# Gated cross-retention block followed by a routed mixture of experts

A Trainium2 kernel in raw Bass, and a series of changes to it. Each change is traced through the code, then its result is given.

The kernel handles 2048 tokens as 16 tiles of 128, taken in 8 units of 256 through the retention part and then as 23 slot tiles through the expert part. Each engine has its own instruction stream: the sync queue loads most inputs, the tensor engine transposes and multiplies into PSUM banks, the scalar and vector engines empty those banks, and the pool engine adds rotated parts and issues the indirect gathers and scatters. Buffers indexed by `r` or `j` come in pairs, and gathered rows use a ring of 12. Semaphores order everything across engines; the pool first raises every semaphore in `ring_counts` by `START` = 5, so that a wait for an earlier use of a buffer passes in the first rounds. On the vector engine `chain` makes a step wait for the one before it.

## The inputs

The reference program's inputs, by name, type and shape:

~~~text
x: float32 [32, 64, 128]
ctx_1024: float32 [32, 64, 128]
L0_xattn_W_Q: float32 [16, 128, 8]
L0_xattn_W_K: float32 [16, 128, 8]
L0_xattn_W_V: float32 [16, 128, 8]
L0_xattn_g_w: float32 [128, 128]
L0_xattn_g_b: float32 [128]
L0_xattn_out_w: float32 [128, 128]
L0_xattn_out_b: float32 [128]
L0_ffn_Wg: float32 [128, 8]
L0_ffn_bg: float32 [8]
L0_ffn_W1: float32 [8, 128, 512]
L0_ffn_b1: float32 [8, 512]
L0_ffn_W2: float32 [8, 512, 128]
L0_ffn_b2: float32 [8, 128]
~~~

## The kernel

This version passes the check below. Parts that the changes do not touch are left out, as marked.

~~~python
from contextlib import ExitStack
import numpy as np
import concourse.bass as bass
from concourse import mybir
F32 = mybir.dt.float32
BF16 = mybir.dt.bfloat16
I32 = mybir.dt.int32
ALU = mybir.AluOpType
ACT = mybir.ActivationFunctionType
AX = mybir.AxisListType
P = 128
BATCH, SEQ, D = 32, 64, 128
HEADS, HD = 16, 8
TOKENS = BATCH * SEQ
TILES = TOKENS // P
UNIT = 2 * P
UNITS = TOKENS // UNIT
UB = UNIT // SEQ
GROUPS = 4
GH = HEADS // GROUPS
Q = 32
QUARTER = TOKENS // 4
QT = TILES // 4
EXPERTS, HIDDEN = 8, 512
HC = HIDDEN // P
SLOT_TILES = TILES + EXPERTS - 1
ROW = 2 * D + 1
EPS = 1e-5
RING = 12
NO_TOKEN = 1 << 16
CONST_PARTS = [("ident", P), ("rotary", 4 * SEQ), ("causal", SEQ), ("head_in_group", GH),
# ... lines 32 to 38 left out
CONST_WIDTH = _at
EARLY_CONSTS = CONST_AT["head_mean"][0]
ATTN_WEIGHTS = ["q", "q_pair_swapped", "k", "k_pair_swapped", "v_transposed", "gate", "out"]
def build(nc, x, ctx, w_attn, g_b, out_b, w_gate, b_gate, w1, b1, w2, b2, consts, out):
    stack = ExitStack()
    with stack:
        def sb(name, shape, dt=F32):
            return stack.enter_context(nc.sbuf_tensor(name, shape, dt))
        def bank(name):
            return stack.enter_context(nc.psum_tensor(name, [P, 512], F32))
        def sem(name):
            return stack.enter_context(nc.semaphore(name))
        token_rows = nc.dram_tensor("token_rows", [TOKENS, ROW], F32, kind="Internal").ap()
        cst = sb("cst", [P, CONST_WIDTH])
        wat = sb("wat", [P, len(ATTN_WEIGHTS), P])
        w_v = sb("w_v", [P, P])
        warm = sb("warm", [P, 512], BF16)
        unused = sb("unused", [P, 4])
        gate_bias = sb("gate_bias", [P, 1])
        out_bias = sb("out_bias", [P, D])
        router_bias = sb("router_bias", [P, EXPERTS])
        router_w = sb("router_w", [P, Q])
        w1_all = sb("w1_all", [P, EXPERTS * HIDDEN])
        w2_all = sb("w2_all", [P, EXPERTS * HC * D])
# ... lines 63 to 67 left out
        mean_var = sb("mean_var", [P, TILES, 2])
        std = sb("std", [P, TILES])
        rstd = sb("rstd", [P, TILES])
        xn = [sb(f"xn{r}", [P, 2, D]) for r in range(2)]
# ... lines 72 to 141 left out
        def const(name, *dims):
            at, width = CONST_AT[name]
            part = cst[:, at:at + width]
            if dims:
                part = part.rearrange("p (a b) -> p a b", a=dims[0])
            return part
        consts_in, late_consts_in, attn_w_in, bias_in, expert_w_in = map(
            sem, ("consts_in", "late_consts_in", "attn_w_in", "bias_in", "expert_w_in"))
        x_in = [sem(f"x_in{c}") for c in range(4)]
        ctx_ld = [sem(f"ctx_ld{r}") for r in range(2)]
        zeroed, warm_zeroed = map(sem, ("zeroed", "warm_zeroed"))
        xb_done = sem("xb_done")
        dve_step = sem("dve_step")
# ... lines 155 to 169 left out
        chosen_done, ranks_done, lanes_done, inverse_done, indices_done = map(
            sem, ("chosen_done", "ranks_done", "lanes_done", "inverse_done", "indices_done"))
        rows_out, weights_out = map(sem, ("rows_out", "weights_out"))
        got = [sem(f"got{u}") for u in range(RING)]
        scattered = [sem(f"scattered{u}") for u in range(RING)]
        slotT_done, slotT_copied, w1_copied = map(sem, ("slotT_done", "slotT_copied", "w1_copied"))
        hidden_done, silu_done, y_done, y_biased, out_done = map(
            sem, ("hidden_done", "silu_done", "y_done", "y_biased", "out_done"))
        START = 4 + 1
        ring_counts = [xT_done, gv_done, scores_done, av_done, ret_done, sim_done, kg_done, qh_done,
                       slotT_copied, hidden_done, silu_done, y_done, y_biased]
        block = stack.enter_context(nc.Block())
        @block.sync
        def _(sp):
            x_tiles = x.rearrange("(t p) d -> p t d", p=P)
            ctx_units = ctx.rearrange("(m j p) d -> m p j d", p=P, j=2)
            def load_ctx(m, r):
                sp.wait_ge(xT_done, START + m - 1)
                sp.dma_start(ctx_in[r][:, :, :],
                             ctx_units[m] if isinstance(m, int)
                             else ctx_units[bass.ds(m, 1)].rearrange("m p j d -> (m p) j d")
                             ).then_inc(ctx_ld[r], 16)
            for c in range(4):
                sp.dma_start(x_all[:, QT * c:QT * c + QT, :], x_tiles[:, QT * c:QT * c + QT, :]).then_inc(x_in[c], 16)
                if c == 0:
                    load_ctx(0, 0)
                    sp.dma_start(wat[:, :, :], w_attn).then_inc(attn_w_in, 16)
            load_ctx(1, 1)
            sp.dma_start(cst[:, EARLY_CONSTS:CONST_WIDTH], consts[:, EARLY_CONSTS:CONST_WIDTH]).then_inc(late_consts_in, 16)
            for m in range(2, UNITS):
                load_ctx(m, m % 2)
            sp.dma_start(w1_all[:, :], w1).then_inc(expert_w_in, 16)
            sp.dma_start(w2_all[:, :], w2).then_inc(expert_w_in, 16)
            sp.dma_start(b1_all[:, :], b1).then_inc(expert_w_in, 16)
            sp.dma_start(b2_all[:, :], b2.partition_broadcast(P)).then_inc(expert_w_in, 16)
            row_tiles = token_rows.rearrange("(t p) r -> p t r", p=P)
            for c in range(4):
                sp.wait_ge(xn2_done, c + 1)
                sp.dma_start(row_tiles[:, QT * c:QT * c + QT, 0:2 * D], rows[:, QT * c:QT * c + QT, :]
                             ).then_inc(rows_out, 16)
            sp.wait_ge(weight_done, 1)
            with nc.allow_non_contiguous_dma(reason="one weight per token"):
                sp.dma_start(row_tiles[:, :, 2 * D:ROW], top_weight[:, :].unsqueeze(2)).then_inc(weights_out, 16)
        @block.gpsimd
        def _(pool):
            for count in ring_counts:
                pool.sem_inc(count, START)
            for r in range(2):
                pool.memset(k_groups[r][:, :, :], 0.0).then_inc(zeroed, 1)
                pool.memset(v_batches[r][:, :, :, :], 0.0).then_inc(zeroed, 1)
            def add_k(m, r):
                pool.wait_ge(k_rotated, m + 1)
                pool.wait_ge(kg_done, START + m - 1)
                pool.tensor_tensor(k_sum[r][:, :], k_parts[:, 0, :], k_parts[:, 1, :], ALU.add).then_inc(k_summed, 1)
            add_k(0, 0)
            pool.wait_ge(bias_in, 64)
            for c in range(4):
                pool.wait_ge(x_in[c], 16)
                tiles = slice(QT * c, QT * c + QT)
                pool.tensor_tensor(x_plus_b[:, tiles, :], x_all[:, tiles, :],
                                   out_bias[:, :].unsqueeze(1).broadcast_to([P, QT, D]), ALU.add).then_inc(xb_done, 1)
                if c == 0:
                    add_k(1, 1)
            with pool.Fori(0, (UNITS - 2) // 2) as n:
                for r in range(2):
                    add_k(2 * n + 2 + r, r)
            for c in range(4):
                cols = slice(QUARTER * c, QUARTER * c + QUARTER)
                pool.wait_ge(ret_done, START + QT * (c + 1))
                pool.wait_ge(gv_copied, 2 * (c + 1))
                pool.tensor_tensor(ret_gate[:, cols], retT[:, cols], gateT[:, cols], ALU.mult).then_inc(ret_gated, 1)
            last_row = pool.to_reg(TOKENS - 1)
            pool.wait_ge(indices_done, 1)
            pool.wait_ge(rows_out, 64)
            pool.wait_ge(weights_out, 16)
            def gather(i):
                u = i % RING
                if i >= RING:
                    pool.wait_ge(scattered[u], 16 * (i // RING))
                pool.indirect_dma_start(out=got_rows[u][:, :], out_offset=None, in_=token_rows[:, :],
                                        in_offset=bass.IndirectOffsetOnAxis(ap=indices[:, 0, i:i + 1], axis=0),
                                        bounds_check=last_row, oob_is_err=False).then_inc(got[u], 16)
            def scatter(i):
                pool.wait_ge(out_done, i + 1)
                pool.indirect_dma_start(out=out[:, :],
                                        out_offset=bass.IndirectOffsetOnAxis(ap=indices[:, 1, i:i + 1], axis=0),
                                        in_=got_rows[i % RING][:, 0:D], in_offset=None,
                                        bounds_check=last_row, oob_is_err=False).then_inc(scattered[i % RING], 16)
            AHEAD = RING - 2
            for i in range(AHEAD):
                gather(i)
            for i in range(SLOT_TILES):
                if i + AHEAD < SLOT_TILES:
                    gather(i + AHEAD)
                scatter(i)
            for u in range(RING):
                pool.wait_ge(scattered[u], 16 * len(range(u, SLOT_TILES, RING)))
        @block.scalar
        def _(act):
            act.dma_start(cst[:, 0:EARLY_CONSTS], consts[:, 0:EARLY_CONSTS]).then_inc(consts_in, 16)
            act.wait_ge(warm_zeroed, 1)
            nc.scalar.activation(unused[:, 0:1], warm[:, 0:1], ACT.Sqrt)
            act.dma_start(gate_bias[:, :], g_b).then_inc(bias_in, 16)
            def roots(tiles, step):
                act.wait_ge(var_done, step)
                nc.scalar.activation(std[:, tiles], rstd[:, tiles], ACT.Sqrt).then_inc(std_done, 1)
            roots(slice(0, QT), 1)
            act.dma_start(out_bias[:, :], out_b.partition_broadcast(P)).then_inc(bias_in, 16)
            act.dma_start(router_bias[:, :], b_gate.partition_broadcast(P)).then_inc(bias_in, 16)
            act.dma_start(router_w[:, :], w_gate).then_inc(bias_in, 16)
            act.wait_ge(wv_done, 1)
            nc.scalar.activation(w_v[:, :], bank_gv[:, 0:P], ACT.Copy).then_inc(wv_copied, 1)
            act.wait_ge(bias_in, 64)
            act.wait_ge(consts_in, 16)
            act.wait_ge(zeroed, 4)
            head_mask = const("head_in_group")
            def copy_transposed(m, r):
                act.wait_ge(xT_done, START + m + 1)
                act.wait_ge(gv_done, START + m - 1)
                nc.scalar.activation(xcT[r][:, :], bank_t[:, :], ACT.Copy).then_inc(xcT_done, 1)
            def split_q(m, r):
                act.wait_ge(q_summed, m + 1)
                act.wait_ge(scores_done, START + 4 * (m - 1))
                for h in range(GH):
                    last = nc.scalar.activation(q_heads[r][:, :, h, :], q_sum[r][:, :].rearrange("p (b i) -> p b i", b=UB),
                                                ACT.Copy, scale=head_mask[:, h:h + 1])
                last.then_inc(qh_done, 1)
            def split_k(m, r):
                act.wait_ge(k_summed, m + 1)
                act.wait_ge(scores_done, START + 4 * (m - 1))
                for g in range(GROUPS):
                    last = nc.scalar.activation(k_groups[r][Q * g:Q * g + Q, g, :], k_sum[r][Q * g:Q * g + Q, :], ACT.Copy)
                last.then_inc(kg_done, 1)
            def gate_and_values(m, r):
                act.wait_ge(gv_done, START + m + 1)
                act.wait_ge(av_done, START + 2 * (m - 1))
                nc.scalar.activation(gateT[:, bass.ds(m * UNIT, UNIT)], bank_gv[:, 0:UNIT], ACT.Silu,
                                     bias=gate_bias[:, 0:1])
                values = bank_gv[:, UNIT:2 * UNIT].rearrange("p (j f) -> p j f", j=2)
                nc.scalar.activation(v_batches[r][0:64, :, 0, :], values[0:64], ACT.Copy)
                nc.scalar.activation(v_batches[r][64:128, :, 1, :], values[64:128], ACT.Copy).then_inc(gv_copied, 1)
            def first_head(m, j):
                tile = 2 * m + j
                act.wait_ge(av_done, START + tile + 1)
                act.wait_ge(ret_done, START + tile)
                nc.scalar.activation(ret_sum[j][:, 0, :].rearrange("p (b i) -> p b i", b=2),
                                     bank_o[j][:, :].rearrange("p (b h i) -> p b h i", b=2, h=GH)[:, :, 0, :],
                                     ACT.Copy, scale=head_mask[:, 0:1]).then_inc(head0_done, 1)
            def unit(m, r, more=True):
                if more:
                    copy_transposed(m + 1, 1 - r)
                first_head(m, 0)
                if more:
                    split_q(m + 1, 1 - r)
                    split_k(m + 1, 1 - r)
                    gate_and_values(m + 1, 1 - r)
                first_head(m, 1)
            copy_transposed(0, 0)
            roots(slice(QT, TILES), 2)
            nc.scalar.activation(unused[:, 1:2], warm[:, 0:1], ACT.Silu)
            split_q(0, 0)
            gate_and_values(0, 0)
            with act.Fori(0, (UNITS - 2) // 2) as n:
                for r in range(2):
                    unit(2 * n + r, r)
            unit(UNITS - 2, 0)
            unit(UNITS - 1, 1, more=False)
            for c in range(4):
                cols = slice(QUARTER * c, QUARTER * c + QUARTER)
                act.wait_ge(ret_done, START + QT * (c + 1))
                act.wait_ge(xb_done, c + 1)
                nc.scalar.activation(squares[:, cols], retT[:, cols], ACT.Square).then_inc(squared, 1)
            act.wait_ge(hvar_eps, 1)
            nc.scalar.activation(head_std[:, :], head_var[:, :], ACT.Sqrt).then_inc(hstd_done, 1)
            def copy_xn2T(c):
                act.wait_ge(xn2T_done, c + 1)
                nc.scalar.activation(xn2T[:, QUARTER * c:QUARTER * c + QUARTER], bank_s[c % 2][:, :], ACT.Copy
                                     ).then_inc(xn2T_copied, 1)
            for c in range(4):
                act.wait_ge(var2_done, c + 1)
                nc.scalar.activation(std2[:, QT * c:QT * c + QT], var_eps2[:, QT * c:QT * c + QT], ACT.Sqrt
                                     ).then_inc(std2_done, 1)
                if c >= 1:
                    copy_xn2T(c - 1)
            copy_xn2T(3)
            act.wait_ge(below_done, 1)
            nc.scalar.activation(powers[:, :, :], below_top[:, :, :], ACT.Exp).then_inc(powers_done, 1)
            act.wait_ge(expert_w_in, 64)
            act.wait_ge(indices_done, 1)
            def silu(i, r):
                e = act.value_load(tile_expert[0:1, bass.ds(i, 1)], min_val=0, max_val=EXPERTS - 1)
                act.wait_ge(hidden_done, START + i + 1)
                act.wait_ge(y_done, START + i - 1)
                h_bank = (bank_q, bank_k)[r]
                for c in range(HC):
                    last = nc.scalar.activation(hiddenT[r][:, c, :], h_bank[:, P * c:P * c + P], ACT.Silu,
                                                bias=b1_all[:, bass.ds(e * HC + c, 1)])
                last.then_inc(silu_done, 1)
            for i in range(SLOT_TILES):
                silu(i, i % 2)
        @block.vector
        def _(dve):
            steps = [0]
            def chain(ins):
                steps[0] += 1
                ins.then_inc(dve_step, 1)
                dve.wait_ge(dve_step, steps[0])
            nc.vector.memset(warm[:, :], 0.0).then_inc(warm_zeroed, 1)
            def statistics(first, end):
                for t in range(first, end):
                    if t % QT == 0:
                        dve.wait_ge(x_in[t // QT], 16)
                    last = nc.vector.bn_stats(stats[:, t, :], x_all[:, t, :])
                return last
            def variances(first, end):
                for t in range(first, end):
                    last = nc.vector.bn_aggr(mean_var[:, t, :], stats[:, t, :])
                chain(last)
                nc.vector.tensor_scalar(rstd[:, first:end], mean_var[:, first:end, 1], EPS, None, ALU.add
                                        ).then_inc(var_done, 1)
            def invert_std(first, end, step):
                dve.wait_ge(std_done, step)
                nc.vector.reciprocal(rstd[:, first:end], std[:, first:end]).then_inc(rstd_done, 1)
                dve.wait_ge(rstd_done, step)
            chain(statistics(0, QT))
            variances(0, QT)
            invert_std(0, QT, 1)
            rotary = const("rotary", 4)
            causal = const("causal").unsqueeze(1).broadcast_to([P, 2 * GH, SEQ])
            head_mask = const("head_in_group")
            def normalise(m, r):
                dve.wait_ge(xT_done, START + m - 1)
                for j in range(2):
                    tile = 2 * m + j
                    last = nc.vector.tensor_scalar(
                        xn[r][:, j, :], x_all[:, bass.ds(tile, 1), :].rearrange("p a d -> p (a d)"),
                        mean_var[:, bass.ds(tile, 1), 0:1].rearrange("p a b -> p (a b)"),
                        rstd[:, bass.ds(tile, 1)], ALU.subtract, ALU.mult)
                last.then_inc(xn_done, 1)
            def rotate(parts, bank, table):
                return nc.vector.tensor_tensor(
                    parts[:, :, :].rearrange("p s (b i) -> p s b i", b=UB),
                    bank[:, :].rearrange("p (s b i) -> p s b i", s=2, b=UB),
                    rotary[:, table:table + 2, :].unsqueeze(2).broadcast_to([P, 2, UB, SEQ]), ALU.mult)
            def rotate_qk(m, r):
                dve.wait_ge(q_done, m + 1)
                dve.wait_ge(q_summed, m)
                rotate(q_parts, bank_q, 0).then_inc(q_rotated, 1)
                dve.wait_ge(k_done, m + 1)
                dve.wait_ge(k_summed, m)
                rotate(k_parts, bank_k, 2).then_inc(k_rotated, 1)
                dve.wait_ge(q_rotated, m + 1)
                dve.wait_ge(qh_done, START + m - 1)
                nc.vector.tensor_tensor(q_sum[r][:, :], q_parts[:, 0, :], q_parts[:, 1, :], ALU.add
                                        ).then_inc(q_summed, 1)
            def mask_scores(m, j):
                tile = 2 * m + j
                for gp in range(2):
                    dve.wait_ge(scores_done, START + 4 * m + 2 * j + gp + 1)
                    if gp == 0:
                        dve.wait_ge(av_done, START + tile)
                    nc.vector.tensor_tensor(sim[j][:, gp, :].rearrange("p (h i) -> p h i", i=SEQ),
                                            bank_s[gp][:, :].rearrange("p (h i) -> p h i", i=SEQ),
                                            causal, ALU.mult).then_inc(sim_done, 1)
            def add_heads(m, j):
                tile = 2 * m + j
                products = bank_o[j][:, :].rearrange("p (b h i) -> p b h i", b=2, h=GH)
                dve.wait_ge(head0_done, tile + 1)
                for h in range(1, GH):
                    if h > 1:
                        dve.wait_ge(head_added, 2 * tile + h - 1)
                    before = ret_sum[j][:, h - 1, :].rearrange("p (b i) -> p b i", b=2)
                    after = ret_sum[j][:, h, :] if h < GH - 1 else retT[:, bass.ds(tile * P, P)]
                    ins = nc.vector.scalar_tensor_tensor(
                        out=after.rearrange("p (b i) -> p b i", b=2), in0=products[:, :, h, :],
                        scalar=head_mask[:, h:h + 1], in1=before, op0=ALU.mult, op1=ALU.add)
                    ins.then_inc(head_added if h < GH - 1 else ret_done, 1)
            def unit(m, r, more=1):
                mask_scores(m, 0)
                if more:
                    rotate_qk(m + 1, 1 - r)
                add_heads(m, 0)
                mask_scores(m, 1)
                if more == 2 or more is True:
                    normalise(m + 2, r)
                add_heads(m, 1)
            normalise(0, 0)
            normalise(1, 1)
            chain(statistics(QT, TILES))
            variances(QT, TILES)
            dve.wait_ge(consts_in, 16)
            rotate_qk(0, 0)
            invert_std(QT, TILES, 2)
            dve.wait_ge(k_summed, 1)
            dve.wait_ge(zeroed, 4)
            for g in range(GROUPS):
                last = nc.vector.tensor_copy(k_groups[0][Q * g:Q * g + Q, g, :], k_sum[0][Q * g:Q * g + Q, :])
            last.then_inc(kg_done, 1)
            with dve.Fori(0, (UNITS - 2) // 2) as n:
                for r in range(2):
                    unit(2 * n + r, r, more=2)
            unit(UNITS - 2, 0, more=1)
            unit(UNITS - 1, 1, more=0)
            dve.wait_ge(hvar_done, 1)
            nc.vector.tensor_scalar(head_var[:, :], bank_t[:, :], EPS, None, ALU.add).then_inc(hvar_eps, 1)
            dve.wait_ge(hstd_done, 1)
            nc.vector.reciprocal(head_rstd[:, :], head_std[:, :]).then_inc(hrstd_done, 1)
            def close_attention(c):
                dve.wait_ge(spread_done, c + 1)
                dve.wait_ge(ret_gated, c + 1)
                if c >= 2:
                    dve.wait_ge(proj_done, c - 1)
                nc.vector.tensor_tensor(attn[c % 2][:, :], (bank_q, bank_k)[c % 2][:, :],
                                        ret_gate[:, QUARTER * c:QUARTER * c + QUARTER], ALU.mult
                                        ).then_inc(attn_done, 1)
            def residual(c):
                tiles = slice(QT * c, QT * c + QT)
                dve.wait_ge(proj_done, c + 1)
                dve.wait_ge(xb_done, c + 1)
# ... lines 489 to 491 left out
                dve.wait_ge(x1_done, c + 1)
                for t in range(QT * c, QT * c + QT):
                    last = nc.vector.bn_stats(stats2[:, t, :], rows[:, t, D:2 * D])
                chain(last)
                for t in range(QT * c, QT * c + QT):
                    last = nc.vector.bn_aggr(mean_var2[:, t, :], stats2[:, t, :])
                chain(last)
                nc.vector.tensor_scalar(var_eps2[:, tiles], mean_var2[:, tiles, 1], EPS, None, ALU.add
                                        ).then_inc(var2_done, 1)
            def normalise2(c):
                tiles = slice(QT * c, QT * c + QT)
                dve.wait_ge(std2_done, c + 1)
                chain(nc.vector.reciprocal(rstd2[:, tiles], std2[:, tiles]))
                for t in range(QT * c, QT * c + QT):
                    last = nc.vector.tensor_scalar(rows[:, t, 0:D], rows[:, t, D:2 * D], mean_var2[:, t, 0:1],
                                                   rstd2[:, t:t + 1], ALU.subtract, ALU.mult)
                last.then_inc(xn2_done, 1)
# ... lines 509 to 521 left out
            dve.wait_ge(logits_turned, 1)
            turned = bank_t[:, :].rearrange("p (k c e) -> p c k e", k=QT, c=4)[:, :, :, 0:EXPERTS]
            chain(nc.vector.tensor_tensor(
                logits[:, :, :].rearrange("p (c k) e -> p c k e", c=4), turned,
                router_bias[:, :].unsqueeze(1).unsqueeze(1).broadcast_to([P, 4, QT, EXPERTS]), ALU.add))
            chain(nc.vector.tensor_reduce(top[:, :], logits[:, :, :], AX.X, ALU.max))
            top_b = top[:, :].unsqueeze(2).broadcast_to(te)
# ... lines 529 to 588 left out
            def fetch_w1(i, r):
                e = dve.value_load(tile_expert[0:1, bass.ds(i, 1)], min_val=0, max_val=EXPERTS - 1)
                dve.wait_ge(hidden_done, START + i - 1)
                nc.vector.tensor_copy(w1_now[r][:, :], w1_all[:, bass.ds(e * HIDDEN, HIDDEN)]).then_inc(w1_copied, 1)
            def copy_slotT(i, r):
                dve.wait_ge(slotT_done, i + 1)
                dve.wait_ge(hidden_done, START + i - 1)
                nc.vector.tensor_copy(slotT[r][:, :], bank_s[r][:, 0:P]).then_inc(slotT_copied, 1)
            def finish(i, r, u):
                e = dve.value_load(tile_expert[0:1, bass.ds(i, 1)], min_val=0, max_val=EXPERTS - 1)
                dve.wait_ge(y_done, START + i + 1)
                nc.vector.tensor_tensor(y_bias[r][:, :], bank_o[r][:, 0:D], b2_all[:, bass.ds(e * D, D)], ALU.add
                                        ).then_inc(y_biased, 1)
                dve.wait_ge(y_biased, START + i + 1)
                nc.vector.scalar_tensor_tensor(out=got_rows[u][:, 0:D], in0=y_bias[r][:, :],
                                               scalar=got_rows[u][:, 2 * D:ROW], in1=got_rows[u][:, D:2 * D],
                                               op0=ALU.mult, op1=ALU.add).then_inc(out_done, 1)
            for i in range(2):
                fetch_w1(i, i)
                copy_slotT(i, i)
            for i in range(SLOT_TILES):
                if i + 2 < SLOT_TILES:
                    fetch_w1(i + 2, i % 2)
                    copy_slotT(i + 2, i % 2)
                finish(i, i % 2, i % RING)
        @block.tensor
        def _(pe):
            mm = nc.tensor.matmul
            ident = const("ident")
            def keep_warm(n):
                for _ in range(n):
                    mm(bank_s[0][:, :], warm[:, 0:P], warm[:, :], start=True, stop=True)
            pe.wait_ge(warm_zeroed, 1)
            keep_warm(14)
            pe.wait_ge(consts_in, 16)
            pe.wait_ge(attn_w_in, 16)
            mm(bank_gv[:, 0:P], wat[:, 4, :], const("centre"), start=True, stop=True).then_inc(wv_done, 1)
            def turn(m, r, round_):
                pe.wait_ge(xn_done, m + 1)
                pe.wait_ge(ctx_ld[r], 16 * (round_ + 1))
                pe.wait_ge(xcT_done, m)
                for s, src in enumerate((xn[r], ctx_in[r])):
                    for j in range(2):
                        at = s * UNIT + j * P
                        last = nc.tensor.transpose(bank_t[:, at:at + P], src[:, j, :], ident)
                last.then_inc(xT_done, 1)
            def project_qk(m, r):
                pe.wait_ge(xcT_done, m + 1)
                for bank, w, src, free, done in ((bank_q, 0, 0, q_rotated, q_done), (bank_k, 2, UNIT, k_rotated, k_done)):
                    pe.wait_ge(free, m)
                    for s in range(2):
                        last = mm(bank[:, s * UNIT:s * UNIT + UNIT], wat[:, w + s, :], xcT[r][:, src:src + UNIT],
                                  start=True, stop=True)
                    last.then_inc(done, 1)
            def project_gv(m, r):
                pe.wait_ge(gv_copied, m)
                mm(bank_gv[:, 0:UNIT], wat[:, 5, :], xcT[r][:, 0:UNIT], start=True, stop=True)
                for j in range(2):
                    last = mm(bank_gv[:, UNIT + P * j:UNIT + P * j + P],
                              xcT[r][:, UNIT + P * j:UNIT + P * j + P], w_v[:, :], start=True, stop=True)
                last.then_inc(gv_done, 1)
            def scores(m, r, j):
# ... lines 651 to 658 left out
                            last = mm(bank_s[gp][SEQ * b:SEQ * b + SEQ, 256 * gi:256 * gi + 256],
                                      k_groups[r][:, 2 * gp + gi, at:at + SEQ],
                                      q_heads[r][:, 2 * j + b, :, :].rearrange("p h i -> p (h i)"),
                                      start=True, stop=True)
                    last.then_inc(scores_done, 1)
            def products(m, r, j):
                tile = 2 * m + j
                if j == 0:
                    pe.wait_ge(gv_copied, m + 1)
                pe.wait_ge(sim_done, START + 4 * m + 2 * j + 2)
                pe.wait_ge(ret_done, START + tile)
                for b in range(2):
                    for g in range(GROUPS):
                        last = mm(bank_o[j][Q * g:Q * g + Q, 256 * b:256 * b + 256],
                                  v_batches[r][:, j, b, Q * g:Q * g + Q],
                                  sim[j][:, g // 2, 256 * (g % 2):256 * (g % 2) + 256], start=True, stop=True)
                last.then_inc(av_done, 1)
            def unit(m, r, next_round, more=True):
                if more:
                    turn(m + 1, 1 - r, next_round)
                scores(m, r, 0)
                if more:
                    project_qk(m + 1, 1 - r)
                products(m, r, 0)
                scores(m, r, 1)
                if more:
                    project_gv(m + 1, 1 - r)
                products(m, r, 1)
            keep_warm(6)
            turn(0, 0, 0)
            project_qk(0, 0)
            pe.wait_ge(wv_copied, 1)
            project_gv(0, 0)
            with pe.Fori(0, (UNITS - 2) // 2) as n:
                unit(2 * n, 0, n)
                unit(2 * n + 1, 1, n + 1)
            unit(UNITS - 2, 0, UNITS // 2 - 1)
            unit(UNITS - 1, 1, 0, more=False)
            pe.wait_ge(late_consts_in, 16)
            pe.wait_ge(xcT_done, UNITS)
            for c in range(4):
                pe.wait_ge(squared, c + 1)
                last = mm(bank_t[Q * c:Q * c + Q, :], const("head_mean"), squares[:, QUARTER * c:QUARTER * c + QUARTER],
                          start=True, stop=True)
            last.then_inc(hvar_done, 1)
            def spread(c):
                if c >= 2:
                    pe.wait_ge(attn_done, c - 1)
                mm((bank_q, bank_k)[c % 2][:, :], const("spread", 4)[:, c, :], head_rstd[:, :],
                   start=True, stop=True).then_inc(spread_done, 1)
            def project_out(c):
                pe.wait_ge(attn_done, c + 1)
                if c >= 2:
                    pe.wait_ge(x1_done, c - 1)
                for t in range(QT):
                    last = mm(bank_o[c % 2][:, P * t:P * t + P], attn[c % 2][:, P * t:P * t + P], wat[:, 6, :],
                              start=True, stop=True)
                last.then_inc(proj_done, 1)
            def turn_xn2(c):
                pe.wait_ge(xn2_done, c + 1)
                if c >= 2:
                    pe.wait_ge(xn2T_copied, c - 1)
                for t in range(QT):
                    last = nc.tensor.transpose(bank_s[c % 2][:, P * t:P * t + P], rows[:, QT * c + t, 0:D], ident)
                last.then_inc(xn2T_done, 1)
            def route(c):
                pe.wait_ge(xn2T_copied, c + 1)
                return mm(bank_gv[Q * c:Q * c + Q, :], router_w[:, :], xn2T[:, QUARTER * c:QUARTER * c + QUARTER],
                          start=True, stop=True)
            pe.wait_ge(bias_in, 64)
            pe.wait_ge(hrstd_done, 1)
            spread(0)
# ... lines 731 to 744 left out
            pe.wait_ge(logitsT_copied, 1)
            for k in range(QT):
                last = nc.tensor.transpose(bank_t[:, P * k:P * k + P], logitsT[:, P * k:P * k + P], ident)
            last.then_inc(logits_turned, 1)
# ... lines 749 to 759 left out
            def turn_rows(i, r, u, round_):
                pe.wait_ge(got[u], 16 * (round_ + 1))
                pe.wait_ge(slotT_copied, START + i - 1)
                nc.tensor.transpose(bank_s[r][:, 0:P], got_rows[u][:, 0:D], ident).then_inc(slotT_done, 1)
            def first_layer(i, r):
                pe.wait_ge(slotT_copied, START + i + 1)
                pe.wait_ge(w1_copied, i + 1)
                pe.wait_ge(silu_done, START + i - 1)
                for c in range(HC):
                    last = mm((bank_q, bank_k)[r][:, P * c:P * c + P], w1_now[r][:, P * c:P * c + P], slotT[r][:, :],
                              start=True, stop=True)
                last.then_inc(hidden_done, 1)
            def second_layer(i, r):
                e = pe.value_load(tile_expert[0:1, bass.ds(i, 1)], min_val=0, max_val=EXPERTS - 1)
                pe.wait_ge(silu_done, START + i + 1)
                pe.wait_ge(y_biased, START + i - 1)
                for c in range(HC):
                    last = mm(bank_o[r][:, 0:D], hiddenT[r][:, c, :], w2_all[:, bass.ds((e * HC + c) * D, D)],
                              start=(c == 0), stop=(c == HC - 1))
                last.then_inc(y_done, 1)
# ... lines 780 to 788 left out
def constants():
# ... lines 790 to 812 left out
    full = {
# ... lines 814 to 822 left out
        "iota": np.tile(p, (P, 1)),
        "tile_no": np.tile(np.arange(TILES), (P, 1)),
        "expert_rank": np.tile(EXPERTS - np.arange(EXPERTS), (P, 1)),
        "tile_edge": np.tile(P * np.arange(TILES), (P, 1)),
        "not_first_tile": np.tile(np.arange(EXPERTS * TILES) % TILES != 0, (P, 1)),
# ... lines 828 to 834 left out
def kernel(x, ctx_1024, L0_xattn_W_Q, L0_xattn_W_K, L0_xattn_W_V, L0_xattn_g_w, L0_xattn_g_b, L0_xattn_out_w,
# ... lines 836 to 838 left out
    def per_head(w):
        return np.asarray(w).transpose(1, 0, 2).reshape(D, D)
# ... lines 841 to 845 left out
    arrays = {
# ... lines 847 to 849 left out
        "g_b": np.asarray(L0_xattn_g_b).reshape(D, 1),
        "out_b": np.asarray(L0_xattn_out_b),
        "w_gate": router,
        "b_gate": np.asarray(L0_ffn_bg),
        "w1": np.asarray(L0_ffn_W1).transpose(1, 0, 2).reshape(D, EXPERTS * HIDDEN),
        "b1": np.asarray(L0_ffn_b1).reshape(EXPERTS * HC, P).T,
# ... lines 856 to 861 left out
    for name, a in arrays.items():
        ins[f"in_{name}"] = np.ascontiguousarray(a)
        args.append(nc.dram_tensor(f"in_{name}", a.shape, mybir.dt.from_np(a.dtype), kind="ExternalInput").ap())
    out = nc.dram_tensor("out", (TOKENS, D), F32, kind="ExternalOutput").ap()
# ... lines 866 to 869 left out
~~~

## The check

Each version is built for the chip and then run in the instruction-level simulator with its race detector on. The run must end, and the outputs must be finite and agree with the reference within bounds. A version can fail by a data race (a PSUM bank conflict among them), a semaphore race, a deadlock, NaN or inf, wrong values, a read of memory that it has not written, or a refusal by the build. The simulator fills memory that was never written with NaN and refuses most reads of bytes that still belong to an earlier tile.

## Change 1, to the kernel above

~~~diff
--- before.py
+++ after.py
@@ -195,6 +195,9 @@
                     load_ctx(0, 0)
                     sp.dma_start(wat[:, :, :], w_attn).then_inc(attn_w_in, 16)
             load_ctx(1, 1)
+            sp.dma_start(out_bias[:, :], out_b.partition_broadcast(P)).then_inc(bias_in, 16)
+            sp.dma_start(router_bias[:, :], b_gate.partition_broadcast(P)).then_inc(bias_in, 16)
+            sp.dma_start(router_w[:, :], w_gate).then_inc(bias_in, 16)
             sp.dma_start(cst[:, EARLY_CONSTS:CONST_WIDTH], consts[:, EARLY_CONSTS:CONST_WIDTH]).then_inc(late_consts_in, 16)
             for m in range(2, UNITS):
                 load_ctx(m, m % 2)
@@ -274,14 +277,8 @@
                 act.wait_ge(var_done, step)
                 nc.scalar.activation(std[:, tiles], rstd[:, tiles], ACT.Sqrt).then_inc(std_done, 1)
             roots(slice(0, QT), 1)
-            act.dma_start(out_bias[:, :], out_b.partition_broadcast(P)).then_inc(bias_in, 16)
-            act.dma_start(router_bias[:, :], b_gate.partition_broadcast(P)).then_inc(bias_in, 16)
-            act.dma_start(router_w[:, :], w_gate).then_inc(bias_in, 16)
             act.wait_ge(wv_done, 1)
             nc.scalar.activation(w_v[:, :], bank_gv[:, 0:P], ACT.Copy).then_inc(wv_copied, 1)
-            act.wait_ge(bias_in, 64)
-            act.wait_ge(consts_in, 16)
-            act.wait_ge(zeroed, 4)
             head_mask = const("head_in_group")
             def copy_transposed(m, r):
                 act.wait_ge(xT_done, START + m + 1)
@@ -325,6 +322,9 @@
                     gate_and_values(m + 1, 1 - r)
                 first_head(m, 1)
             copy_transposed(0, 0)
+            act.wait_ge(bias_in, 64)
+            act.wait_ge(consts_in, 16)
+            act.wait_ge(zeroed, 4)
             roots(slice(QT, TILES), 2)
             nc.scalar.activation(unused[:, 1:2], warm[:, 0:1], ACT.Silu)
             split_q(0, 0)
@@ -619,7 +619,7 @@
                 for _ in range(n):
                     mm(bank_s[0][:, :], warm[:, 0:P], warm[:, :], start=True, stop=True)
             pe.wait_ge(warm_zeroed, 1)
-            keep_warm(14)
+            keep_warm(11)
             pe.wait_ge(consts_in, 16)
             pe.wait_ge(attn_w_in, 16)
             mm(bank_gv[:, 0:P], wat[:, 4, :], const("centre"), start=True, stop=True).then_inc(wv_done, 1)
@@ -684,7 +684,7 @@
                 if more:
                     project_gv(m + 1, 1 - r)
                 products(m, r, 1)
-            keep_warm(6)
+            keep_warm(2)
             turn(0, 0, 0)
             project_qk(0, 0)
             pe.wait_ge(wv_copied, 1)
~~~

The change moves the loads of `out_bias`, `router_bias` and `router_w` to the sync queue, moves the scalar engine's waits on `bias_in`, `consts_in` and `zeroed` below `copy_transposed(0, 0)`, and shortens two `keep_warm` runs. Two things are to be checked: whether nothing the scalar engine runs ahead of the moved waits needs them, and whether `bias_in` reaches 64 without depending on an engine that waits for it.

`copy_transposed(0, 0)` is the scalar work that now runs ahead of the three waits. It reads `bank_t`, writes `xcT[0]`, and waits for `xT_done` at 6 and `gv_done` at 4. The line `head_mask = const("head_in_group")` only forms a view. The data the moved waits guard are used further down: `split_q(0, 0)` scales by `head_mask`, and `gate_and_values(0, 0)` reads `gate_bias` and writes into `v_batches`. Both stand below the waits, so nothing above them needs the three counts.

`bias_in` receives 16 from the scalar engine's `gate_bias` load, issued before `roots(slice(0, QT), 1)`, and 3 × 16 = 48 from the sync queue. Ahead of those 48, sync waits for `xT_done` at 4 and at 5, and the pool's opening `sem_inc` supplies 5 before the pool waits for anything. So 64 is reached without any step that stands behind a wait for it, and it is the exact total of four loads.

The shortened `keep_warm` runs carry no increment, so no count moves.

Verdict: it passes the check.

Result: the version passed the check.

## Change 2, on top of change 1

~~~diff
--- before.py
+++ after.py
@@ -279,6 +279,9 @@
             roots(slice(0, QT), 1)
             act.wait_ge(wv_done, 1)
             nc.scalar.activation(w_v[:, :], bank_gv[:, 0:P], ACT.Copy).then_inc(wv_copied, 1)
+            act.wait_ge(bias_in, 64)
+            act.wait_ge(consts_in, 16)
+            act.wait_ge(zeroed, 4)
             head_mask = const("head_in_group")
             def copy_transposed(m, r):
                 act.wait_ge(xT_done, START + m + 1)
~~~

The change adds waits on `bias_in`, `consts_in` and `zeroed` to the scalar engine after the copy into `w_v`, and keeps the same three waits after `copy_transposed(0, 0)`. Two things are to be checked: whether all three counts are reached without any step the scalar engine has yet to run, and whether the later waits on the same values are still met when reached.

`consts_in` gets its 16 from the load in the scalar engine's first line. `zeroed` gets 2 × 2 = 4 from the pool's memsets, which follow only `sem_inc` calls. `bias_in` gets 16 from the `gate_bias` load, issued above `roots(slice(0, QT), 1)`, and 48 from the sync queue. Sync reaches those three loads after `load_ctx(0, 0)` and `load_ctx(1, 1)`, which want `xT_done` at 4 and 5; the pool's `START` = 5 satisfies both.

What the delayed `copy_transposed(0, 0)` feeds is `xcT_done` for `project_qk(0, 0)`, then the vector engine's `rotate_qk(0, 0)`, then the pool's `add_k(0, 0)`. The memsets precede `add_k(0, 0)`, and sync's `load_ctx(2, 0)`, which needs `xT_done` at 6, stands behind the bias loads. None of the three counts hangs on a scalar step still to come.

The later waits ask through `wait_ge` for 64, 16 and 4 again. Each `then_inc` adds to its count, so values reached once still satisfy them, and the engine passes straight on to `roots(slice(QT, TILES), 2)`.

Verdict: it passes the check.

Result: the version passed the check.

## Change 3, to the kernel above

~~~diff
--- before.py
+++ after.py
@@ -326,7 +326,7 @@
                 first_head(m, 1)
             copy_transposed(0, 0)
             roots(slice(QT, TILES), 2)
-            nc.scalar.activation(unused[:, 1:2], warm[:, 0:1], ACT.Silu)
+            nc.scalar.activation(warm[:, 0:1], warm[:, 0:1], ACT.Silu)
             split_q(0, 0)
             gate_and_values(0, 0)
             with act.Fori(0, (UNITS - 2) // 2) as n:
~~~

The change makes the scalar engine's `ACT.Silu` warm-up activation write its result to `warm[:, 0:1]`, which it also reads, in place of `unused[:, 1:2]`. Two things are to be checked: whether every `keep_warm` matmul that reads `warm` is ordered against this write by a wait, and whether the value left in `warm[:, 0:1]` suits every later reader.

`keep_warm(14)` and `keep_warm(6)` stand ahead of `turn(0, 0, 0)` on the tensor engine, whose last transpose raises `xT_done` from the pool's 5 to 6. Before the new write the scalar engine passes `copy_transposed(0, 0)`, which waits for 6. The Trainium skill's TensorE page says that MATMULs start and complete in program order, and a transpose is one, so all 20 warm-up reads are over by then. The Sqrt warm-up also reads this column: `xT_done` at 6 needs `xn_done`, which follows `invert_std(0, QT, 1)` and so `std_done` from `roots`, a later entry of the same FIFO scalar queue. The vector memset is covered by `warm_zeroed`.

The memset leaves 0.0 in `warm`, and Silu of 0 is 0 · sigmoid(0) = 0, taken in place on one element per partition. The column therefore keeps its value. Tensor work behind the first `products` also follows `gv_copied` at 1, raised by `gate_and_values(0, 0)` after the Silu, so such work would read the same zero, already written.

Verdict: it passes the check.

Result: the version passed the check.

## Change 4, on top of change 1

~~~diff
--- before.py
+++ after.py
@@ -455,7 +455,7 @@
                 add_heads(m, 1)
             normalise(0, 0)
             normalise(1, 1)
-            chain(statistics(QT, TILES))
+            chain(statistics(2 * QT, TILES))
             variances(QT, TILES)
             dve.wait_ge(consts_in, 16)
             rotate_qk(0, 0)
~~~

The change starts the second `statistics` call on the vector engine at tile `2 * QT` in place of `QT`, and leaves the `variances(QT, TILES)` call after it as it was. Two things are to be checked: whether every tile of `stats` that `variances` aggregates has been written, and whether the vector engine's reads of `x_all` in each quarter follow a wait that covers that quarter's load.

`TILES` is 2048 // 128 = 16 and `QT` is 4. The first call, `statistics(0, QT)`, writes `stats` for tiles 0 to 3, and the changed call runs `bn_stats` for tiles 8 to 15. `variances(QT, TILES)` still loops over 4 to 15, so its first `bn_aggr(mean_var[:, t, :], stats[:, t, :])` takes t = 4. `chain` only waits for the last `bn_stats`; it supplies no data for tiles 4 to 7. That first `bn_aggr` reads `stats` memory nobody has written.

The waits on `x_in` sit inside `statistics`, at each t divisible by 4. Starting at 8, the loop waits for `x_in[2]` and `x_in[3]` and skips `x_in[1]`. `normalise(2, 0)`, called from the vector engine's `unit(0, 0)`, reads tiles 4 and 5 of `x_all` with no vector wait on `x_in[1]` itself. That read comes later, because `normalise(0, 0)` and `normalise(1, 1)` use tiles 0 to 3 and the loop begins after `variances(QT, TILES)`. The run stops at the unwritten `stats`.

Verdict: it reads memory that it has not written, or goes out of bounds.

Result: the version read memory that it had not written, or went out of bounds.

~~~text
RuntimeError: Attempt to read data for sbuf tensor stats (id: 21) accessed memory that's uninitialized
~~~

## Change 5, to the kernel above

~~~diff
--- before.py
+++ after.py
@@ -393,6 +393,7 @@
                 dve.wait_ge(rstd_done, step)
             chain(statistics(0, QT))
             variances(0, QT)
+            statistics(QT, 2 * QT)
             invert_std(0, QT, 1)
             rotary = const("rotary", 4)
             causal = const("causal").unsqueeze(1).broadcast_to([P, 2 * GH, SEQ])
~~~

The change adds a `statistics(QT, 2 * QT)` call on the vector engine between `variances(0, QT)` and `invert_std(0, QT, 1)`, while the later `statistics(QT, TILES)` call stays. Two things are to be checked: whether both writes to those tiles of `stats` are ordered with each other and before `bn_aggr` reads them, and whether the earlier wait on `x_in[1]` can be met without later vector work.

The added call writes `stats` for tiles 4 to 7 and has no `chain`; `statistics(QT, TILES)` later writes the same tiles from the same `x_all`. Between the two stands `invert_std(0, QT, 1)`: its `reciprocal` raises `rstd_done`, and `dve.wait_ge(rstd_done, step)` waits for it at 1. That reciprocal was queued after the added `bn_stats` instructions, and the Trainium skill's PSUM page gives VectorE a strict FIFO queue, so its completion covers them and the rewrite is ordered behind. The second call is inside `chain`, which takes `dve_step` to 3 and waits there before `variances(QT, TILES)` runs `bn_aggr`. The earlier `bn_aggr` calls read tiles 0 to 3, which the added call leaves alone.

At t = 4 the added call waits for `x_in[1]` at 16. Sync issues that load after `load_ctx(0, 0)`, which needs `xT_done` at 4, and after the `wat` load. The pool's opening `sem_inc` gives 5, so no vector step is needed. The later wait on the same semaphore asks for 16 again and is already met.

Verdict: it passes the check.

Result: the version passed the check.
